# A change to a kernel

A Trainium2 kernel in raw Bass. Each change is traced through the code before it is run; then its result is given, and at the end why.

## The inputs

From the reference program:

~~~python
kernel_name = 'mk_flamingo_gated_d2_seqx_r4_679b9d'
~~~

The reference program's inputs, by name, type and shape:

~~~text
x: float32 [4, 1024, 256]
ctx_768: float32 [4, 77, 192]
g_xattn: float32 [2]
g_ffn: float32 [2]
L0_xattn_Wq: float32 [256, 256]
L0_xattn_bq: float32 [256]
L0_xattn_Wk: float32 [192, 256]
L0_xattn_bk: float32 [256]
L0_xattn_Wv: float32 [192, 256]
L0_xattn_bv: float32 [256]
L0_xattn_Wo: float32 [256, 256]
L0_xattn_bo: float32 [256]
L0_ffn_Wg: float32 [256, 8]
L0_ffn_W1: float32 [8, 256, 1024]
L0_ffn_b1: float32 [8, 1024]
L0_ffn_W2: float32 [8, 1024, 256]
L0_ffn_b2: float32 [8, 256]
L1_xattn_w_q: float32 [256, 1024]
L1_xattn_w_kv: float32 [192, 2048]
L1_xattn_w_out: float32 [1024, 256]
L1_xattn_b_out: float32 [256]
L1_ffn_W_in: float32 [256, 1024]
L1_ffn_b_in: float32 [1024]
L1_ffn_W_out: float32 [1024, 256]
L1_ffn_b_out: float32 [256]
~~~

## The kernel

This version passes the check below. Parts that the changes do not touch are left out, as marked.

~~~python
import itertools
from contextlib import ExitStack
import concourse.bass as bass
from concourse import mybir
F32 = mybir.dt.float32
BF16 = mybir.dt.bfloat16
I32 = mybir.dt.int32
I16 = mybir.dt.int16
U32 = mybir.dt.uint32
ALU = mybir.AluOpType
ACT = mybir.ActivationFunctionType
AX = mybir.AxisListType.X
RMAX = bass.bass_isa.ReduceOp.max
P = 128
B, N, D = 4, 1024, 256
KEYS, DC = 77, 192
TILES = B * N // P
TPB = N // P
KD = D // P
HEADS = 16
ROWS = HEADS * KEYS
RCH = -(-ROWS // P)
# ... lines 23 to 38 left out
def wait(eng, sem, value):
    if isinstance(value, int) and value <= 0:
        return
    eng.wait_ge(sem, value)
def counted(eng, value):
    return value if isinstance(value, int) else eng.snap(eng.to_reg(value))
class Mem:
    def __init__(self, nc, ctx, sems, tag):
        self.nc, self.ctx, self.sems, self.tag = nc, ctx, sems, tag
    def sb(self, name, shape, dt=F32):
        return self.ctx.enter_context(self.nc.sbuf_tensor(f"{self.tag}_{name}", shape, dt))
    def ps(self, name, shape, dt=F32):
        return self.ctx.enter_context(self.nc.psum_tensor(f"{self.tag}_{name}", shape, dt))
    def sem(self, name):
        self.sems.append(self.nc.alloc_semaphore(name=f"{self.tag}_{name}"))
        return self.sems[-1]
# ... lines 55 to 64 left out
def pieces_of(hpg):
    out = []
    for j, (a, z) in enumerate(SB):
        for g in range(HEADS // hpg):
            lo, hi = max(a, g * hpg), min(z, (g + 1) * hpg)
            if lo < hi:
                out.append((j, g, lo, hi))
    return out
def prologue(nc, io, C):
# ... lines 74 to 89 stand in the diff
            pool.memset(C.ones[:, :], 1.0).then_inc(ones_set, 1)
            pool.memset(C.half[:, :], -0.5).then_inc(ones_set, 1)
            pool.wait_ge(ones_set, 1)
            pool.affine_select(out=C.ident[:, :], in_=C.ident[:, :], compare_op=ALU.not_equal, fill=1.0, base=0,
                               pattern=[[-1, P]], channel_multiplier=1).then_inc(ident_set, 1)
# ... lines 95 to 101 stand in the diff
                    pe.wait_ge(copied, 2 * (b - 1))
                for k, (at, n) in enumerate(CTX_K):
                    pe.transpose(ps[0:n, b % 2, k * KEYS:(k + 1) * KEYS], ctx_rows[:, b, at:at + n],
                                 C.ident[0:KEYS, 0:KEYS]).then_inc(turned, 1)
        @block.vector
        def _(dve):
            dve.memset(C.ctxT[DC - P:DC - P + 1, 1, :, :], 1.0).then_inc(ones_row, 1)
            for b in range(B):
# ... lines 110 to 123 stand in the diff
    LANES = P // 32
    PAIR = 2 * KEYS
# ... lines 126 to 129 left out
    lanes = [[i for q in range(ng * j, ng * j + ng) for i, (c, qq, _) in enumerate(blocks) if qq == q] for j in range(LANES)]
    turns = [i for row in itertools.zip_longest(*lanes) for i in row if i is not None]
    scale = float(dh) ** -0.5
    ctx_rows = (P, DC - P + 1)
    RING, SKEW, NZ = 8, 3, 3
    with ExitStack() as ctx:
        m = Mem(nc, ctx, C.sems, "a0")
# ... lines 137 to 141 left out
        gbo = m.sb("gbo", [P, D])
        kT = m.sb("kT", [P, ng, B, KEYS])
# ... lines 144 to 149 stand in the diff
        kblk = m.sb("kblk", [P, 2, ng, PAIR])
        vmask4 = m.sb("vmask4", [P, RCH, 4])
# ... lines 152 to 160 left out
        xnT = m.sb("xnT", [P, KD, P])
# ... lines 162 to 166 left out
        pT = m.sb("pT", [P, RCH, P])
# ... lines 168 to 172 left out
        ps_p = m.ps("ps_p", [P, 2, 512])
        scores = ps_sc[:, :, 0:BANK].rearrange("p j (x k) -> p j x k", k=KEYS)
        ps_vo = m.ps("ps_vo", [P, 512])
        ps_x, ps_q = ps_xq[:, 0:D], ps_xq[:, D:2 * D]
# ... lines 177 to 182 stand in the diff
        x_stored = [m.sem(f"x_stored{i}") for i in range(2)]
        ahead_in = m.sem("ahead_in")
        piece_in = [m.sem(f"piece_in{i}") for i in range(2)]
        names = ("stats_done", "mean_done", "veps_done", "rstd_done", "shift_done", "xn_done", "turned_x", "xnT_done", "q_done",
                 "qT_done", "k_proj", "kT_done", "k_done", "v_proj", "v_rows_done", "v_done", "scores_done", "max_done", "mx_done", "z_done",
                 "zc_done", "exp_done", "sum_done", "rsum_done", "norm_done", "turned_p", "pT_done", "pv_done",
# ... lines 189 to 195 stand in the diff
        def has(T):
            return 0 <= T < TILES
        def load_projection(eng, dst, name, bias, sem):
            for k, (at, n) in enumerate(CTX_K):
                eng.dma_start(dst[0:n, k, :], w[name][at:at + n, :]).then_inc(sem, 16)
            eng.dma_start(dst[DC - P:DC - P + 1, 1, :], w[bias].unsqueeze(0)).then_inc(sem, 16)
        @block.sync
        def _(sp):
            def load(T, r):
                sp.dma_start(x[:, r, :], x_in[T * P:(T + 1) * P, :]).then_inc(x_loaded[r], 16)
            def load_ahead():
                for i in range(2):
                    sp.wait_ge(x_stored[i], 16 * AHEAD_ROWS // 2)
                sp.dma_start(ahead["x"][:, :, :], x_out[0:AHEAD_ROWS * P, :].rearrange("(t p) d -> p t d", p=P)).then_inc(ahead_in, 16)
            def load_ahead_weights(g):
                cols = slice(g * P, (g + 1) * P)
                for k, (at, n) in enumerate(CTX_K):
                    sp.dma_start(ahead["wkv"][0:n, g, k, :, :],
                                 w_next["wkv"].rearrange("c (o n) -> c o n", o=2)[at:at + n, :, cols]).then_inc(ahead_in, 16)
                sp.dma_start(ahead["wq"][:, g, :, :], w_next["wq"].rearrange("(k p) n -> p k n", p=P)[:, :, cols]).then_inc(ahead_in, 16)
                sp.dma_start(ahead["wo"][:, g, :], w_next["wo"][g * P:(g + 1) * P, :]).then_inc(ahead_in, 16)
            def store_values(pair):
                sp.wait_ge(s["v_rows_done"], pair + 1)
                for b in (2 * pair, 2 * pair + 1):
                    sp.dma_start(v_dram[b].rearrange("(h k) d -> k h d", h=HEADS),
                                 v_rows[:, b, :].rearrange("k (h d) -> k h d", h=HEADS)).then_inc(v_out[pair], 16)
            def load_values(pair):
                whole = (RCH - 1) * P
                sp.wait_ge(v_out[pair], 32)
                for b in (2 * pair, 2 * pair + 1):
                    sp.dma_start(v_flat[:, b, 0:RCH - 1, :], v_dram[b, 0:whole, :].rearrange("(c p) d -> p c d", p=P)
                                 ).then_inc(v_in[pair], 16)
                    sp.dma_start(v_flat[0:ROWS - whole, b, RCH - 1, :], v_dram[b, whole:ROWS, :]).then_inc(v_in[pair], 16)
# ... lines 229 to 234 stand in the diff
            def slot(T, t, b):
                if has(T):
                    wait(sp, s["hi_done"], 2 * (T - 1))
                    wait(sp, s["lo_done"], 2 * (T - 1))
                    sp.dma_start(stage[:, t % 2, 0, :],
                                 split["w1"].rearrange("e (c p) f -> (e c) p f", p=P)
                                 [bass.ds(b * (TPB // 2) + t // 2, 1), :, t % 2 * 512:(t % 2 + 1) * 512]
                                 .rearrange("o p f -> p (o f)")).then_inc(piece_in[t % 2], 16)
                    sp.dma_start(stage[:, t % 2, 1, :].rearrange("p (g d) -> p g d", d=D),
                                 split["w2"].rearrange("e (g p) d -> p (e g) d", p=P)
                                 [:, bass.ds(T * 2, 2), :]).then_inc(piece_in[t % 2], 16)
                if has(T - SKEW):
                    sp.wait_ge(s["xo_done"], T - SKEW + 1)
                    sp.dma_start(x_out[(T - SKEW) * P:(T - SKEW + 1) * P, :],
# ... lines 249 to 270 left out
        def _(pool):
# ... lines 272 to 293 left out
            for c in range(RCH):
                h0 = 2 * first_of[c]
# ... lines 296 to 301 stand in the diff
            def slot(T, t, b):
                u = t % 2
                if has(T + 2):
                    power(T + 2, u)
                if has(T):
# ... lines 307 to 309 left out
                    w1, w2 = split["w1s"], split["w2s"]
                    at, cols = T // 2, slice(u * 512, (u + 1) * 512)
                    pool.tensor_tensor(w1[:, at, 1, cols], stage[:, u, 0, :], w1[:, at, 0, cols],
# ... lines 313 to 326 left out
        def _(pe):
            def turn_x(T):
                pe.wait_ge(s["xn_done"], T + 1)
                wait(pe, s["qT_done"], T)
                for k in range(KD):
                    mm = pe.transpose(ps_x[:, k * P:(k + 1) * P], xn[:, k * P:(k + 1) * P], C.ident[:, :])
                mm.then_inc(s["turned_x"], 1)
            def turn_p(T, j):
                for c in range(4 * j, min(RCH, 4 * j + 4)):
                    n = min(P, ROWS - c * P)
                    mm = pe.transpose(ps_p[0:n, j % 2, c % 4 * P:(c % 4 + 1) * P], z[:, T % NZ, c * P:c * P + n], C.ident[:, :])
                mm.then_inc(s["turned_p"], 1)
            def keys(b0, b1, bank):
                for g in range(ng):
                    n = (b1 - b0) * KEYS
                    out = ps_p[:, 0, g * KEYS:(g + 1) * KEYS] if b1 == 1 else ps_p[:, bank + g, 0:n]
                    for k, rows in enumerate(ctx_rows):
# ... lines 344 to 346 left out
            def values(pair, bank):
                for b in (2 * pair, 2 * pair + 1):
                    for k, rows in enumerate(ctx_rows):
# ... lines 350 to 355 stand in the diff
            pe.wait_ge(queries_in, 32)
            def slot(T, t, b):
                u = t % 2
                if has(T):
                    pe.wait_ge(s["xnT_done"], T + 1)
                    for g in range(ng):
                        for k in range(KD):
# ... lines 363 to 371 stand in the diff
                        mm = pe.matmul(ps_o, attnT[:, g, :], wo[:, g, :], start=(g == 0), stop=(g == ng - 1))
                    mm.then_inc(s["o_done"], 1)
# ... lines 374 to 384 left out
                if has(T - 2):
# ... lines 386 to 388 left out
                    for j in range(2):
                        wait(pe, s["pT_done"], 3 * (T - 3) + 3 - j)
# ... lines 391 to 393 left out
                if has(T - 2):
                    pe.wait_ge(s["pT_done"], 3 * (T - 2) + 1)
# ... lines 396 to 401 left out
                    for i in turns:
                        c, q, half = blocks[i]
                        j, g = q // ng, q % ng
                        if c // 4 >= ready:
                            pe.wait_ge(s["pT_done"], 3 * (T - 2) + c // 4 + 1)
                            ready = c // 4 + 1
                        mine = [cc for cc, qq, _ in blocks if qq == q]
                        n = min(P, ROWS - c * P)
                        mm = pe.matmul(ps_v[32 * j:32 * j + 32, g * P:(g + 1) * P], vblk[0:n, bv % 2, c, half, :], pT[0:n, c, :],
# ... lines 411 to 418 stand in the diff
        @block.scalar
        def _(act):
            def normal(T, u, r):
                act.wait_ge(s["shift_done"], T + 1)
# ... lines 423 to 432 stand in the diff
            for g in range(ng):
                for k, (at, n) in enumerate(CTX_K):
                    act.dma_start(wv[0:n, k, :].rearrange("p (j g d) -> p g j d", j=LANES, g=ng)[:, g, :, :],
                                  w["wv"][at:at + n, g * P:(g + 1) * P].rearrange("p (j d) -> p j d", j=LANES)
                                  ).then_inc(weights_in, 16)
                act.dma_start(wv[DC - P:DC - P + 1, 1, :].rearrange("p (j g d) -> p g j d", j=LANES, g=ng)[:, g, :, :],
                              w["bv"].unsqueeze(0)[:, g * P:(g + 1) * P].rearrange("p (j d) -> p j d", j=LANES)
                              ).then_inc(weights_in, 16)
            act.dma_start(gbo[:, :], w["bo"].partition_broadcast(P)).then_inc(weights_in, 16)
            def v_copy(pair):
# ... lines 443 to 450 stand in the diff
                if has(T - 3):
                    act.wait_ge(s["pv_done"], T - 2)
                    wait(act, s["o_done"], T - 3)
                    act.activation(attnT[:, :, :].rearrange("p g t -> p (g t)"), ps_v, ACT.Copy).then_inc(s["attn_done"], 1)
                if has(T + 1):
                    normal(T + 1, 1 - u, (t + 1) % RING)
                if has(T):
                    act.wait_ge(s["q_done"], T + 1)
                    wait(act, s["scores_done"], T)
# ... lines 460 to 480 stand in the diff
                                                 ACT.Copy)
# ... lines 482 to 496 stand in the diff
            run(act, slot)
        @block.vector
        def _(dve):
# ... lines 500 to 512 left out
            def block_keys(b):
# ... lines 514 to 517 left out
                else:
# ... lines 519 to 523 left out
                    rows = ps_p[:, 0, 0:ng * KEYS].rearrange("p (g k) -> p g k", g=ng)
# ... lines 525 to 528 left out
            def block_values(b):
                dve.wait_ge(v_in[b // 2], 64)
                wait(dve, s["pv_done"], TPB * (b - 1))
# ... lines 532 to 537 left out
            def sums(T, v):
                dve.wait_ge(s["exp_done"], T + 1)
                dve.tensor_reduce(ssum[:, :], z[:, T % NZ, :].rearrange("p (h k) -> p h k", k=KEYS), AX,
                                  ALU.add).then_inc(s["sum_done"], 1)
# ... lines 542 to 554 stand in the diff
                u = t % 2
                if has(T + 2):
# ... lines 557 to 561 left out
                if t == 3 and b + 1 < B:
                    block_keys(b + 1)
                if t == 5 and b + 1 < B:
                    block_values(b + 1)
                if has(T - SKEW):
# ... lines 567 to 572 left out
                    dve.scalar_tensor_tensor(out=xo[:, v, :], in0=ps_o, scalar=C.gate[:, gate_col:gate_col + 1],
                                             in1=x[:, (t - SKEW) % RING, :], op0=ALU.mult,
                                             op1=ALU.add).then_inc(s["xo_done"], 1)
# ... lines 576 to 581 stand in the diff
                    sums(T - 1, (t - 1) % 2)
                if has(T):
# ... lines 584 to 588 left out
                    if has(T - NZ):
                        dve.wait_ge(s["turned_p"], 3 * (T - NZ + 1))
# ... lines 591 to 595 left out
def routing(nc, C, x1_dram, xn_dram, wg, w, folded, ahead):
    CH = 4
    NCH = TILES // CH
# ... lines 599 to 615 left out
    with ExitStack() as ctx:
        m = Mem(nc, ctx, C.sems, "route")
# ... lines 618 to 671 left out
        ps_x = m.ps("ps_x", [P, 2, 512])
# ... lines 673 to 682 left out
        C.rows_stored, C.row_chunks = xn_stored, NCH // 2
        x_in = [None] + [m.sem(f"x_in{b}") for b in range(1, NCH)]
# ... lines 685 to 689 left out
        block = ctx.enter_context(nc.Block())
# ... lines 691 to 703 left out
        def _(sp):
# ... lines 705 to 733 left out
            def load_x(b):
                sp.dma_start(rows(b), x1_v[b]).then_inc(x_in[b], 16)
# ... lines 736 to 770 left out
        def _(pool):
            pool.memset(lower[:, :], 1.0).then_inc(s["const_step"], 1)
            pool.iota(iota_i[:, :], pattern=[[1, P]], base=0, channel_multiplier=0).then_inc(s["const_step"], 1)
            pool.iota(token_i[:, :], pattern=[[P, TILES]], base=0, channel_multiplier=1).then_inc(s["const_step"], 1)
            pool.iota(rank_i[:, :], pattern=[[-1, E]], base=E, channel_multiplier=0).then_inc(s["const_step"], 1)
            pool.wait_ge(s["const_step"], 4)
            pool.affine_select(out=lower[:, :], in_=lower[:, :], compare_op=ALU.is_ge, fill=0.0, base=-1,
                               pattern=[[1, P]], channel_multiplier=-1).then_inc(s["const_step"], 1)
            pool.tensor_copy(iota[:, :], iota_i[:, :]).then_inc(s["const_step"], 1)
            pool.tensor_copy(token[:, :], token_i[:, :]).then_inc(s["const_step"], 1)
            pool.tensor_copy(rank[:, :], rank_i[:, :]).then_inc(s["const_step"], 1)
            for b in range(NCH):
                pool.wait_ge(s["veps_done"], b + 1)
                a = b * CH
                pool.tensor_tensor(rstd[:, a:a + CH], veps[:, a:a + CH], C.half[:, 0:CH],
                                   ALU.pow).then_inc(s["rstd_done"], 1)
            def times_tile(q, v):
                pool.wait_ge(s["high_done"], q + 1)
                tiles = iota[:, bass.ds(q * RI, RI)].unsqueeze(1).unsqueeze(3).broadcast_to((P, TOPK, RI, NSUB))
                pool.tensor_tensor(high_tok[:, v, :, :, 1, :], high_hot[:, v, :, :, :], tiles,
                                   ALU.mult).then_inc(s["tile_done"], 1)
            run_inversion(times_tile)
        @block.tensor
        def _(pe):
            def turn(i):
# ... lines 796 to 800 left out
                mm.then_inc(s["turned"], 1)
# ... lines 802 to 923 left out
        def _(act):
            def project(g):
                u = g % 2
                for i, (dst, n, by) in enumerate(((kT, B * KEYS, 1.0), (vT, B * KEYS, 1.0), (wqT, D, 64 ** -0.5))):
                    act.wait_ge(filled, proj_at[g] + i + 1)
                    act.activation(dst[:, u, :], ps_f[:, (proj_at[g] + i) % NF, 0:n], ACT.Copy, scale=by).then_inc(emptied, 1)
            def fold_keys(g):
                for k in range(KD):
                    wait(act, k_stored[k], 16 * g)
                    for i in range(2):
                        fill = out_at[g] + 2 * k + i
                        act.wait_ge(filled, fill + 1)
                        act.activation(kst[:, k, :, i * KEYS:(i + 1) * KEYS],
                                       ps_f[:, fill % NF, 0:B * KEYS].rearrange("p (b n) -> p b n", b=B),
                                       ACT.Copy).then_inc(emptied, 1)
            def fold_values(g):
                for q in range(4):
# ... lines 941 to 944 left out
                    act.activation(vst[0:KEYS, i, 2 * pair:2 * pair + 2, :].rearrange("p b d -> p (b d)"),
                                   ps_f[0:KEYS, fill % NF, :], ACT.Copy).then_inc(emptied, 1)
            def high(i):
                act.wait_ge(s["turned"], i + 1)
                wait(act, s["lT_done"], i // 2 - 1)
                act.activation(xT[:, i % 4, :], ps_x[:, i % 2, :], ACT.Copy).then_inc(s["xT_done"], 1)
            project(0)
            for q in range(QUADS + 2):
# ... lines 953 to 955 left out
                if 1 <= q <= QUADS:
                    act.wait_ge(s["lT_done"], q)
                    wait(act, s["logits_done"], q - 2)
                    act.activation(lT[:, (q - 1) % 2, :], ps_lT[:, 0:P], ACT.Copy).then_inc(s["lT_copied"], 1)
# ... lines 960 to 1003 left out
        def _(dve):
            def statistics(b):
                if b:
                    dve.wait_ge(x_in[b], 16)
# ... lines 1008 to 1050 left out
            dve.tensor_scalar(C.top[:, :, :], top[:, :, :], C.gate[:, 2:3], None, ALU.mult).then_inc(s["both_done"], 1)
# ... lines 1052 to 1127 left out
def experts(nc, C, xn_dram, y_dram, split, b1, b2, w_in, w_out, folded):
# ... lines 1129 to 1141 left out
    with ExitStack() as ctx:
        m = Mem(nc, ctx, C.sems, "exp")
# ... lines 1144 to 1164 left out
        ps_x = m.ps("ps_x", [P, 2, 512])
# ... lines 1166 to 1173 left out
        gathered = [[m.sem(f"gathered{v}_{u}") for u in range(SUB)] for v in range(2)]
# ... lines 1175 to 1177 left out
        C.slots_stored = stored
        block = C.block
# ... lines 1180 to 1185 left out
        def has(j):
            return 0 <= j < NST
# ... lines 1188 to 1194 left out
        def _(sp):
# ... lines 1196 to 1221 left out
            def store_job(n):
                sp.wait_ge(s["job_done"], n + 1)
                if n == OUT0 - 1:
# ... lines 1225 to 1229 left out
                    sp.dma_start(in_scales[:, :], folded["scales"].partition_broadcast(P)).then_inc(s["scale_in"], 16)
# ... lines 1231 to 1243 left out
            sp.dma_start(b2_all[:, :, :].rearrange("p e d -> p (e d)"),
                         b2.rearrange("e d -> (e d)").partition_broadcast(P)).then_inc(s["b2_in"], 16)
# ... lines 1246 to 1263 left out
        def _(pool):
            def step(j, v, n):
                if not has(j):
                    return
                if has(j - 2):
                    pool.wait_ge(s["turned_x"], j - 1)
                    for u in subs(j - 2):
                        pool.wait_ge(gathered[v][u], 16 * n)
                for u in subs(j):
                    for stored_rows in C.rows_stored:
                        pool.wait_ge(stored_rows, 16 * C.row_chunks)
                    at = C.token_of[:, sub_at(j) + u:sub_at(j) + u + 1]
                    pool.indirect_dma_start(out=xg[:, v, u, :], out_offset=None, in_=xn_dram[:, :],
                                            in_offset=bass.IndirectOffsetOnAxis(ap=at.bitcast(U32), axis=0)
                                            ).then_inc(gathered[v][u], 16)
            run(pool, step)
        @block.tensor
        def _(pe):
            def turn_x(j, v, n):
# ... lines 1283 to 1290 left out
                mm.then_inc(s["turned_x"], 1)
# ... lines 1292 to 1345 left out
        def _(act):
# ... lines 1347 to 1352 left out
            def step(j, v, n):
# ... lines 1354 to 1370 left out
                if SPLIT0 <= j < JOBS:
                    act.wait_ge(job_loaded[v], 16 * (n + 1))
                    wait(act, job_stored[v], outputs_before(j))
                    act.activation(job_hi[:, v, 0:PW], job_in[:, v, 0:PW], ACT.Copy).then_inc(s["job_high"], 1)
            run(act, step)
        @block.vector
        def _(dve):
# ... lines 1378 to 1472 left out
def folded_attention(nc, C, x1_dram, y_dram, x_out, folded, bo, gate_col, b_next, gate_next, b_in):
    RING, GR, LAST, AHEAD = 8, 4, 4, 4
    NSB = len(SB)
    with ExitStack() as ctx:
        m = Mem(nc, ctx, C.sems, "a1")
# ... lines 1478 to 1502 left out
        ps_x = m.ps("ps_x", [P, 512])
        ps_p = m.ps("ps_p", [P, 3, 512])
# ... lines 1505 to 1507 left out
        gathered = [[m.sem(f"gathered{r}_{c}") for c in range(TOPK)] for r in range(GR)]
# ... lines 1509 to 1517 left out
        C.attended, C.attended_stored = s, x_stored
        block = C.block
# ... lines 1520 to 1522 left out
        def has(T):
            return not isinstance(T, int) or 0 <= T < TILES
        @block.sync
        def _(sp):
            def load(T, r):
                sp.dma_start(x[:, r, :], x1_dram[bass.ds(T * P, P), :]).then_inc(x_loaded[r], 16)
# ... lines 1529 to 1549 left out
            for i, bias in enumerate((bo, b_next)):
                sp.dma_start(gbo[:, i, :], bias.partition_broadcast(P)).then_inc(bias_in, 16)
# ... lines 1552 to 1555 left out
            def slot(T, t, b):
                if has(T - 3):
                    sp.wait_ge(s["xob_done"], T - 2)
                    sp.dma_start(x_out[bass.ds((T - 3) * P, P), :], xob[:, (t - 3) % 2, :]).then_inc(x_stored[(t - 3) % 2], 16)
# ... lines 1560 to 1573 left out
        def _(pool):
# ... lines 1575 to 1593 left out
            for i, col in enumerate((gate_col, gate_next)):
                pool.tensor_scalar(gbo[:, i, :], gbo[:, i, :], C.gate[:, col:col + 1], None, ALU.mult).then_inc(gbo_done, 1)
# ... lines 1596 to 1622 left out
        def _(pe):
            def turn_x(T, u):
# ... lines 1625 to 1628 left out
                mm.then_inc(s["turned_x"], 1)
            turn_x(0, 0)
            def slot(T, t, b):
                u = t % 2
                if has(T - 2):
                    pe.wait_ge(s["norm_done"], T - 1)
                    for j, c0, c1, n in full:
# ... lines 1636 to 1640 left out
                        if c1 != RCH - 1:
                            mm.then_inc(s["turned_p"], 1)
# ... lines 1643 to 1672 left out
        def _(act):
            def high_x(T, u):
                act.wait_ge(s["turned_x"], T + 1)
                wait(act, s["scores_done"], NSB * (T - 1))
                act.activation(xhi[:, u, :, :].rearrange("p k t -> p (k t)"), ps_x[:, 0:D],
                               ACT.Copy).then_inc(s["xhi_done"], 1)
            high_x(0, 0)
            def slot(T, t, b):
                u = t % 2
                if has(T - 2):
                    wait(act, s["o_done"], T - 2)
                    for j, c0, c1, n in full:
                        if c0 < RCH - 1:
                            act.wait_ge(s["turned_p"], 3 * (T - 2) + j + 1)
# ... lines 1687 to 1708 left out
        def _(dve):
# ... lines 1710 to 1728 left out
            def ln(T, u, r):
                dve.wait_ge(s["rstd_done"], T + 1)
                wait(dve, s["turned_x"], T - 1)
# ... lines 1732 to 1815 left out
def ffn(nc, C, x3_dram, out_dram):
# ... lines 1817 to 1819 left out
    with ExitStack() as octx:
# ... lines 1821 to 1834 left out
        with ExitStack() as ctx:
            m = Mem(nc, ctx, C.sems, "f1")
# ... lines 1837 to 1847 left out
            ps_x = m.ps("ps_x", [P, 2, 2, 512])
# ... lines 1849 to 1853 left out
            block = C.block
# ... lines 1855 to 1862 left out
            def has(g):
                return not isinstance(g, int) or 0 <= g < NG
            @block.vector
            def _(dve):
# ... lines 1867 to 1877 left out
                def integers(g, v):
# ... lines 1879 to 1881 left out
                    for p in range(2):
                        dve.wait_ge(s["scaled"], g * 2 + p + 1)
                        wait(dve, s["turned"], g * 2 + p - 3)
# ... lines 1885 to 1913 left out
            def _(pe):
# ... lines 1915 to 1919 left out
                def step(g, v):
                    if has(g):
                        for p in range(2):
# ... lines 1923 to 1928 left out
                            mm.then_inc(s["turned"], 1)
# ... lines 1930 to 1944 left out
            def _(act):
                def step(g, v):
                    if has(g):
                        wait(act, s["h_done"], (g - 1) * FCH)
                        for p in range(2):
                            act.wait_ge(s["turned"], g * 2 + p + 1)
                            act.activation(xhi[:, v, :, p * 2 * P:(p + 1) * 2 * P],
                                           ps_x[:, v, p, :].rearrange("p (k t) -> p k t", k=KD), ACT.Copy).then_inc(s["hi_done"], 1)
                    if has(g - 1):
                        for f in range(FCH):
                            act.wait_ge(s["h_done"], (g - 1) * FCH + f + 1)
                            act.activation(hid[:, f, bass.ds((g - 1) * GT, GT)], ps_h[:, f % 4, :], ACT.Gelu,
                                           bias=C.b_in[:, f:f + 1], scale=in_step[:, f:f + 1]).then_inc(s["gelu_done"], 1)
                act.activation(warm[:, :], C.half[:, 0:1], ACT.Gelu)
                act.wait_ge(s["step"], 5)
                for stored in C.attended_stored:
                    act.wait_ge(stored, 16 * TILES // 2)
                act.wait_ge(C.attended["w_loaded"], 48)
                run(act, step)
        with ExitStack() as ctx:
            m = Mem(nc, ctx, C.sems, "f3")
# ... lines 1966 to 1975 left out
            x_in = [m.sem(f"x_in{i}") for i in range(2)]
            stored = [m.sem(f"stored{v}") for v in range(2)]
            block = C.block
# ... lines 1979 to 1982 left out
            def has(g):
                return 0 <= g < NG
# ... lines 1985 to 1991 left out
            def _(sp):
                def load(g, v):
                    sp.dma_start(x[:, v, :, :], x3_v[g]).then_inc(x_in[v], 16)
                sp.wait_ge(C.rounded, 2 * 4)
                load(0, 0)
                load(1, 1)
                def step(g, v, n):
                    if has(g - 1):
                        for r in range(G):
                            sp.wait_ge(s["y_done"], (g - 1) * G + r + 1)
                            sp.dma_start(out_dram[(g - 1) * GT + r * P:(g - 1) * GT + (r + 1) * P, :], y[:, 1 - v, r, :]).then_inc(stored[1 - v], 16)
                        if has(g + 1):
                            load(g + 1, 1 - v)
                run(sp, step)
                for v in range(2):
                    sp.wait_ge(stored[v], 16 * G * NG // 2)
            @block.scalar
            def _(act):
                def scale(g, i):
                    part = group(g, *ACT_PARTS[i])
                    act.activation(part, part, ACT.Identity, bias=magic[:, 0:1],
                                   scale=h_scale[:, 0:1]).then_inc(s["scaled_act"], 1)
                def high(g, v, f):
                    if f < DVE_F:
                        act.wait_ge(s["scaled_dve"], g + 1)
                    else:
                        act.wait_ge(s["scaled_act"], len(ACT_PARTS) * g + (1 if f < ACT_PARTS[0][1] else 2))
                    if f == 0 and has(g - 2):
                        act.wait_ge(s["o_done"], g - 1)
                    act.activation(hhi[:, v, f, :], integer(g, f), ACT.Copy,
                                   scale=out_step[:, f:f + 1]).then_inc(s["hi_done"], 1)
                act.wait_ge(s["magic_set"], 1)
                scale(0, 0)
                def step(g, v, n):
                    if not has(g):
                        return
                    for f in range(FCH):
                        if g == 0 and f == 2:
                            scale(0, 1)
                        high(g, v, f)
                        if has(g + 1) and f == 2:
                            scale(g + 1, 0)
                        if has(g + 1) and f == 5:
                            scale(g + 1, 1)
                run(act, step)
            @block.vector
            def _(dve):
                def scale(g):
                    part = group(g, 0, DVE_F)
                    dve.tensor_scalar(part, part, h_scale[:, 0:1], MAGIC, ALU.mult, ALU.add).then_inc(s["scaled_dve"], 1)
                def low(g, v, f):
                    dve.wait_ge(s["hi_done"], g * FCH + f + 1)
                    if f == 0 and has(g - 2):
                        dve.wait_ge(s["o_done"], g - 1)
                    dve.scalar_tensor_tensor(out=hlo[:, v, f, :], in0=integer(g, f), scalar=out_step[:, f:f + 1],
                                             in1=hhi[:, v, f, :], op0=ALU.mult, op1=ALU.subtract).then_inc(s["lo_done"], 1)
                def residual(g, w, r, n):
                    if r == 0:
                        dve.wait_ge(s["o_done"], g + 1)
                        dve.wait_ge(x_in[w], 16 * n)
                    if has(g - 2):
                        dve.wait_ge(stored[w], 16 * G * (n - 1))
                    dve.scalar_tensor_tensor(out=y[:, w, r, :], in0=ps[:, w, r, 0:D], scalar=C.gate[:, 3:4],
                                             in1=x[:, w, r, :], op0=ALU.mult, op1=ALU.add).then_inc(s["y_done"], 1)
                dve.memset(magic[:, :], MAGIC).then_inc(s["magic_set"], 1)
                scale(0)
                def step(g, v, n):
                    for f in range(FCH):
                        if has(g):
                            low(g, v, f)
                            if has(g + 1) and f == 5:
                                scale(g + 1)
                        if has(g - 1) and 2 <= f < 2 + G:
                            residual(g - 1, 1 - v, f - 2, n + v)
                run(dve, step)
            @block.tensor
            def _(pe):
                def step(g, v, n):
                    if not has(g):
                        return
                    for f in range(FCH):
                        pe.wait_ge(s["hi_done"], g * FCH + f + 1)
                        for r in range(G):
                            if f == 0 and has(g - 2):
                                pe.wait_ge(s["y_done"], (g - 2) * G + r + 1)
                            pe.matmul(ps[:, v, r, 0:D], hhi[:, v, f, r * P:(r + 1) * P], C.wo_q[:, f, :],
                                      start=(f == 0), stop=False)
                        pe.wait_ge(s["lo_done"], g * FCH + f + 1)
                        for r in range(G):
                            mm = pe.matmul(ps[:, v, r, 0:D], hlo[:, v, f, r * P:(r + 1) * P], C.wo_q[:, f, :],
                                           start=False, stop=(f == FCH - 1))
                    mm.then_inc(s["o_done"], 1)
                run(pe, step)
class Consts:
    pass
def program(nc, io, out):
    x1_dram, x3_dram, xn_dram = (nc.dram_tensor(n, (B * N, D), F32).ap() for n in ("x1", "x3", "xn2"))
    y_dram = nc.dram_tensor("y_slots", (NSUB * P, D), F32).ap()
    cols = B * KD * ROWS
# ... lines 2091 to 2094 left out
    v_dram = nc.dram_tensor("v_heads", (B, ROWS, D // HEADS), F32).ap()
    x_dram = io["x"].rearrange("b n d -> (b n) d")
    out_dram = out.rearrange("b n d -> (b n) d")
    with ExitStack() as ctx:
        C = Consts()
        C.sems = []
        m = Mem(nc, ctx, C.sems, "all")
        C.ident = m.sb("ident", [P, P])
        C.ones = m.sb("ones", [P, P])
        C.half = m.sb("half", [P, TPB])
        C.gate = m.sb("gate", [P, 4])
        C.ctxT = m.sb("ctxT", [P, 2, B, KEYS])
        C.top = m.sb("top", [P, TOPK, TILES])
        C.slots = m.sb("slots", [P, TOPK, TILES], I32)
        C.expert = m.sb("expert", [P, NST], I32)
# ... lines 2110 to 2116 stand in the diff
                     "w1s": mm.sb("w1s", [P, E * KD, 2, F], BF16), "w2s": mm.sb("w2s", [P, E * FCH, 2 * D], BF16)}
            w0 = {"wq": io["L0_xattn_Wq"], "bq": io["L0_xattn_bq"], "wk": io["L0_xattn_Wk"], "bk": io["L0_xattn_bk"],
                  "wv": io["L0_xattn_Wv"], "bv": io["L0_xattn_bv"], "wo": io["L0_xattn_Wo"], "bo": io["L0_xattn_bo"]}
            w1 = {"wq": io["L1_xattn_w_q"], "wkv": io["L1_xattn_w_kv"], "wo": io["L1_xattn_w_out"]}
            with ExitStack() as front:
# ... lines 2122 to 2128 stand in the diff
            experts(nc, C, xn_dram, y_dram, split, io["L0_ffn_b1"], io["L0_ffn_b2"], io["L1_ffn_W_in"],
                    io["L1_ffn_W_out"], folded)
        C.wi_q = m.sb("wi_q", [P, KD, F], BF16)
        C.wo_q = m.sb("wo_q", [P, FCH, D], BF16)
        C.b_in = m.sb("b_in", [P, FCH])
        C.xn4 = m.sb("xn4", [P, TILES, D])
        C.xn4_max = m.sb("xn4_max", [P, TILES])
        folded_attention(nc, C, x1_dram, y_dram, x3_dram, folded, io["L1_xattn_b_out"], 1, io["L1_ffn_b_out"], 3,
                         io["L1_ffn_b_in"])
        ffn(nc, C, x3_dram, out_dram)
_INS = ["x", "ctx_768", "g_xattn", "g_ffn", "L0_xattn_Wq", "L0_xattn_bq", "L0_xattn_Wk", "L0_xattn_bk", "L0_xattn_Wv",
# ... lines 2140 to 2142 left out
def kernel(**inputs):
# ... lines 2144 to 2148 left out
    arrays, io = {}, {}
    for name in _INS:
        a = _np.ascontiguousarray(inputs[name])
        arrays[f"in_{name}_dram"] = a
        io[name] = nc.dram_tensor(f"in_{name}_dram", a.shape, _mybir.dt.from_np(a.dtype), kind="ExternalInput").ap()
# ... lines 2154 to 2157 left out
~~~

## The check

Each version is built for the chip and then run in the instruction-level simulator with its race detector on. The run must end, and the outputs must be finite and agree with the reference within bounds. A version can fail by a data race, a semaphore race, a deadlock, NaN or inf, wrong values, a read of memory that it has not written, or a refusal by the build. The simulator fills memory that was never written with NaN and refuses most reads of bytes that still belong to an earlier tile. The race detector takes semaphore waits and drains, with what follows from them, as order. Queue order serves between TensorE's matmuls and transposes, except in the row-tile case below; on another engine it does not order a compute instruction's write after an earlier compute instruction's read, whatever the distance. It also counts as data races, when nothing orders them, two engines on one PSUM bank and 32-partition quadrant, reads included; two matmuls from different row tiles of one tiling mode into one bank and quadrant; and two Pool instructions in which different Q7 cores both read or both write the same 16 partitions, the cores being counted from each operand's start partition. A wait on an engine's compute instruction covers its earlier compute instructions. Most reads of SBUF or PSUM bytes last written under another tensor's name are refused, padding included.

## Change 1, to the kernel above

~~~diff
--- before.py
+++ after.py
@@ -74,16 +74,14 @@
     with ExitStack() as ctx:
         m = Mem(nc, ctx, C.sems, "pro")
         ctx_rows = m.sb("ctx_rows", [KEYS, B, DC])
-        g_row = m.sb("g_row", [P, 4])
         ps = m.ps("ps", [P, 2, 512])
         loaded, ones_set, ident_set, turned, copied = (m.sem(x) for x in ("loaded", "ones", "ident", "turned", "copied"))
-        tanh_done, ones_row = m.sem("tanh_done"), m.sem("ones_row")
-        block = ctx.enter_context(nc.Block())
+        ones_row = m.sem("ones_row")
+        C.ctx_copied, C.ones_row = copied, ones_row
+        block = C.block
         @block.sync
         def _(sp):
             sp.dma_start(ctx_rows[:, :, :], io["ctx_768"].rearrange("b k d -> k b d")).then_inc(loaded, 16)
-            sp.dma_start(g_row[:, 0:2], io["g_xattn"].partition_broadcast(P)).then_inc(loaded, 16)
-            sp.dma_start(g_row[:, 2:4], io["g_ffn"].partition_broadcast(P)).then_inc(loaded, 16)
         @block.gpsimd
         def _(pool):
             pool.memset(C.ident[:, :], 0.0).then_inc(ones_set, 1)
@@ -95,7 +93,7 @@
             pool.wait_ge(ones_set, 3)
         @block.tensor
         def _(pe):
-            pe.wait_ge(loaded, 48)
+            pe.wait_ge(loaded, 16)
             pe.wait_ge(ident_set, 1)
             for b in range(B):
                 if b >= 2:
@@ -110,14 +108,7 @@
                 dve.wait_ge(turned, 2 * (b + 1))
                 for k, (at, n) in enumerate(CTX_K):
                     dve.tensor_copy(C.ctxT[0:n, k, b, :], ps[0:n, b % 2, k * KEYS:(k + 1) * KEYS]).then_inc(copied, 1)
-            dve.wait_ge(copied, 2 * B)
-            dve.wait_ge(ones_row, 1)
-        @block.scalar
-        def _(act):
-            act.wait_ge(loaded, 48)
-            act.activation(C.gate[:, :], g_row[:, :], ACT.Tanh).then_inc(tanh_done, 1)
-            act.wait_ge(tanh_done, 1)
-def attention(nc, C, x_in, x_out, w, gate_col, split, v_dram, ahead, w_next):
+def attention(nc, C, x_in, x_out, w, gate_col, split, v_dram, ahead, w_next, g_in):
     hpg = 8
     ng = HEADS // hpg
     dh = P // hpg
@@ -144,6 +135,7 @@
         v_rows = split["w1s"][0:KEYS, E * KD - 1, :, :].rearrange("p c f -> p (c f)").bitcast(F32).rearrange("p (b d) -> p b d", b=B)
         v_flat = split["w1s"][:, E * KD - 2, :, :].rearrange("p c f -> p (c f)").bitcast(F32)[:, 0:B * RCH * dh].rearrange(
             "p (b c d) -> p b c d", b=B, c=RCH)
+        g_row = m.sb("g_row", [P, 4])
         kmask8 = m.sb("kmask8", [P, hpg])
         kmask = m.sb("kmask", [P, 2])
         vmask = m.sb("vmask", [P, RCH, HEADS])
@@ -177,6 +169,7 @@
         ps_v, ps_o = ps_vo[:, 0:D], ps_vo[:, D:2 * D]
         keys_in, weights_in, gbo_done = m.sem("keys_in"), m.sem("weights_in"), m.sem("gbo_done")
         queries_in = m.sem("queries_in")
+        gates_in, tanh_done = m.sem("gates_in"), m.sem("tanh_done")
         v_out = [m.sem(f"v_out{i}") for i in range(B // 2)]
         v_in = [m.sem(f"v_in{i}") for i in range(B // 2)]
         x_loaded = [m.sem(f"x_loaded{i}") for i in range(RING)]
@@ -189,7 +182,7 @@
                  "attn_done", "o_done", "xo_done", "xb_done", "mask_step", "kmask_done", "limit_set", "hi_done", "lo_done")
         s = {n: m.sem(n) for n in names}
         N_WEIGHTS = 8
-        block = ctx.enter_context(nc.Block())
+        block = C.block
         def run(eng, slot):
             for T in range(TILES + SKEW):
                 slot(T, T % TPB, T // TPB)
@@ -229,6 +222,8 @@
             load(0, 0)
             load_projection(sp, wk, "wk", "bk", keys_in)
             load(1, 1)
+            for i in range(2):
+                sp.dma_start(g_row[:, 2 * i:2 * i + 2], g_in[i].partition_broadcast(P)).then_inc(gates_in, 16)
             sp.dma_start(wo[:, :, :], w["wo"].rearrange("(g p) n -> p g n", p=P)).then_inc(weights_in, 16)
             for r in range(2, RING - SKEW):
                 load(r, r)
@@ -296,6 +291,7 @@
                 n = min(4, HEADS - h0)
                 pool.tensor_copy(vmask4[:, c, 0:n], vmask[:, c, h0:h0 + n]).then_inc(s["mask_step"], 1)
             pool.wait_ge(weights_in, 16 * N_WEIGHTS)
+            pool.wait_ge(tanh_done, 1)
             pool.tensor_scalar(gbo[:, :], gbo[:, :], C.gate[:, gate_col:gate_col + 1], None,
                                ALU.mult).then_inc(gbo_done, 1)
             pool.wait_ge(gbo_done, 1)
@@ -350,6 +346,8 @@
                         mm = pe.matmul(ps_p[0:KEYS, bank, b % 2 * D:(b % 2 + 1) * D], C.ctxT[0:rows, k, b, :],
                                        wv[0:rows, k, :], start=(k == 0), stop=(k == 1))
                 mm.then_inc(s["v_proj"], 1)
+            pe.wait_ge(C.ctx_copied, 2 * B)
+            pe.wait_ge(C.ones_row, 1)
             pe.wait_ge(keys_in, 16 * 3)
             keys(0, 1, 0)
             turn_x(0)
@@ -363,9 +361,6 @@
                             mm = pe.matmul(ps_q[:, g * P:(g + 1) * P], wq[:, k, g * P:(g + 1) * P], xnT[:, k, :],
                                            start=(k == 0), stop=(k == KD - 1))
                     mm.then_inc(s["q_done"], 1)
-                if T == 0:
-                    pe.wait_ge(weights_in, 16 * N_WEIGHTS)
-                    values(0, 1)
                 if has(T - 3):
                     pe.wait_ge(s["attn_done"], T - 2)
                     for g in range(ng):
@@ -411,8 +406,10 @@
                                        start=(c == mine[0]), stop=(c == mine[-1]))
                     mm.then_inc(s["pv_done"], 1)
                 if T == 0:
+                    pe.wait_ge(weights_in, 16 * N_WEIGHTS)
+                    values(0, 1)
+                if T == 1:
                     values(1, 0)
-                if T == 1:
                     pe.wait_ge(s["v_rows_done"], 2)
                     keys(1, B, 0)
             run(pe, slot)
@@ -423,10 +420,6 @@
                 wait(act, s["turned_x"], T)
                 act.activation(xn[:, :], x[:, r, :], ACT.Identity, scale=rstd[:, u:u + 1],
                                bias=shift[:, u:u + 1]).then_inc(s["xn_done"], 1)
-            def turned(T):
-                act.wait_ge(s["turned_x"], T + 1)
-                wait(act, s["q_done"], T)
-                act.activation(xnT[:, :, :].rearrange("p k t -> p (k t)"), ps_x, ACT.Copy).then_inc(s["xnT_done"], 1)
             act.dma_start(wq[:, :, :], w["wq"].rearrange("(k p) n -> p k n", p=P)).then_inc(queries_in, 16)
             with nc.allow_non_contiguous_dma(reason="a short bias, one element to a partition"):
                 act.dma_start(bq[:, :], w["bq"].rearrange("(g p) -> p g", p=P)).then_inc(queries_in, 16)
@@ -443,8 +436,9 @@
                 act.wait_ge(s["v_proj"], pair + 1)
                 act.activation(v_rows[:, 2 * pair:2 * pair + 2, :].rearrange("p b d -> p (b d)"),
                                ps_p[0:KEYS, 1 - pair, :], ACT.Copy).then_inc(s["v_rows_done"], 1)
+            act.wait_ge(gates_in, 32)
+            act.activation(C.gate[:, :], g_row[:, :], ACT.Tanh).then_inc(tanh_done, 1)
             normal(0, 0, 0)
-            turned(0)
             act.wait_ge(queries_in, 32)
             def slot(T, t, b):
                 u = t % 2
@@ -460,21 +454,22 @@
                     for g in range(ng):
                         ins = act.activation(qT[:, g, :], ps_q[:, g * P:(g + 1) * P], ACT.Identity, bias=bq[:, g:g + 1])
                     ins.then_inc(s["qT_done"], 1)
-                if T == 0:
-                    v_copy(0)
                 if has(T - 1):
                     zt = z[:, (T - 1) % NZ, :]
                     act.wait_ge(s["z_done"], T)
                     act.activation(zt, zt, ACT.Relu, scale=-1.0).then_inc(s["zc_done"], 1)
                     act.wait_ge(s["zc_done"], T)
                     act.activation(zt, zt, ACT.Exp, scale=-scale).then_inc(s["exp_done"], 1)
+                if has(T - 2):
+                    wait(act, s["pv_done"], T - 2)
+                    act.wait_ge(s["turned_p"], 3 * (T - 2) + 1)
+                    act.activation(pT[:, 0:4, :].rearrange("p c t -> p (c t)"), ps_p[:, 0, :], ACT.Copy).then_inc(s["pT_done"], 1)
                 if has(T):
                     act.wait_ge(piece_in[u], 32 * (T // 2 + 1))
                     act.activation(split["w1s"][:, T // 2, 0, u * 512:(u + 1) * 512],
                                    stage[:, u, 0, :], ACT.Copy).then_inc(s["hi_done"], 1)
                 if has(T - 2):
-                    wait(act, s["pv_done"], T - 2)
-                    for j in range(3):
+                    for j in range(1, 3):
                         act.wait_ge(s["turned_p"], 3 * (T - 2) + j + 1)
                         if j < 2:
                             ins = act.activation(pT[:, 4 * j:4 * j + 4, :].rearrange("p c t -> p (c t)"), ps_p[:, j, :],
@@ -482,15 +477,14 @@
                         else:
                             ins = act.activation(pT[:, RCH - 2:RCH, :].rearrange("p c t -> p (c t)"), ps_p[:, 0, 0:2 * P], ACT.Copy)
                         ins.then_inc(s["pT_done"], 1)
-                if has(T + 1):
-                    turned(T + 1)
                 if has(T):
                     act.activation(split["w2s"][:, 2 * T:2 * T + 2, 0:D],
                                    stage[:, u, 1, :].rearrange("p (g d) -> p g d", d=D),
                                    ACT.Copy).then_inc(s["hi_done"], 1)
                 if T == 0:
+                    v_copy(0)
+                if T == 1:
                     v_copy(1)
-                if T == 1:
                     act.wait_ge(s["k_proj"], 2)
                     act.activation(kT[:, :, 1:B, :].rearrange("p g b k -> p g (b k)"), ps_p[:, 0:ng, 0:(B - 1) * KEYS],
                                    ACT.Copy).then_inc(s["kT_done"], 1)
@@ -542,13 +536,19 @@
                 dve.wait_ge(s["sum_done"], T + 1)
                 wait(dve, s["norm_done"], T - 1)
                 dve.reciprocal(rsum[:, v, :], ssum[:, :]).then_inc(s["rsum_done"], 1)
+            def turned(T):
+                dve.wait_ge(s["turned_x"], T + 1)
+                wait(dve, s["q_done"], T)
+                dve.tensor_copy(xnT[:, :, :].rearrange("p k t -> p (k t)"), ps_x).then_inc(s["xnT_done"], 1)
             ln_stats(0, 0, 0, 0)
             ln_mean(0, 0)
             ln_shift(0, 0)
             ln_stats(1, 1, 1, 0)
             ln_mean(1, 1)
             block_keys(0)
+            turned(0)
             ln_shift(1, 1)
+            dve.wait_ge(tanh_done, 1)
             dve.memset(limit[:, :], CLAMP / scale).then_inc(s["limit_set"], 1)
             dve.wait_ge(s["limit_set"], 1)
             def slot(T, t, b):
@@ -576,6 +576,8 @@
                 if has(T):
                     dve.wait_ge(s["scores_done"], T + 1)
                     dve.tensor_reduce(mx[:, :].rearrange("p (j x) -> p j x", j=LANES), scores, AX, ALU.max).then_inc(s["max_done"], 1)
+                if has(T + 1):
+                    turned(T + 1)
                 if has(T + 2):
                     ln_shift(T + 2, u)
                 if has(T - 1):
@@ -2110,7 +2112,6 @@
         C.token_of = m.sb("token_of", [P, NSUB], I32)
         C.wi_step = m.sb("wi_step", [P, FCH])
         C.wo_step = m.sb("wo_step", [P, FCH])
-        prologue(nc, io, C)
         with ExitStack() as moe:
             mm = Mem(nc, moe, C.sems, "moe")
             split = {"w1": io["L0_ffn_W1"], "w2": io["L0_ffn_W2"],
@@ -2122,7 +2123,9 @@
                 fm = Mem(nc, front, C.sems, "front")
                 ahead = {"wkv": fm.sb("wkv", [P, 2, 2, 2, P]), "wq": fm.sb("wq", [P, 2, KD, P]), "wo": fm.sb("wo", [P, 2, D]),
                          "x": fm.sb("x", [P, AHEAD_ROWS, D])}
-                attention(nc, C, x_dram, x1_dram, w0, 0, split, v_dram, ahead, w1)
+                with nc.Block() as C.block:
+                    prologue(nc, io, C)
+                    attention(nc, C, x_dram, x1_dram, w0, 0, split, v_dram, ahead, w1, (io["g_xattn"], io["g_ffn"]))
                 clear_semaphores(nc, C)
                 routing(nc, C, x1_dram, xn_dram, io["L0_ffn_Wg"], w1, folded, ahead)
             C.block = ctx.enter_context(nc.Block())
~~~

### Trace

1. Inventory, in the diff's order.
   - Prologue: `g_row`, its two DMAs, the Tanh and the final DVE waits go. `ctx_rows` and `ps` stay under the local ExitStack. `block = C.block`. The PE wait on `loaded` drops from 48 to 16.
   - Attention declarations: `g_row` [P,4] is added, with semaphores `gates_in` and `tanh_done`, and the block becomes `C.block`.
   - SP: two gate DMAs. Pool: a wait on `tanh_done`.
   - PE: waits on `ctx_copied` 8 and `ones_row` 1. `values(0, 1)` moves to the end of slot 0 and `values(1, 0)` to slot 1 (ps_p banks 1 and 0).
   - ACT: `turned` is removed, Tanh added, the first pT copy moved ahead of the w1s copy, and both v_copy calls moved later.
   - DVE: `turned` is added as a tensor_copy from ps_x to xnT, plus a `tanh_done` wait.
   - Program: prologue and attention share one Block, inside `front`.

2. Gate path. SP issues `g_row[:, 2 * i:2 * i + 2]` for i=0 and 1, giving gates_in 16 + 16 = 32. ACT does `act.wait_ge(gates_in, 32)`, so both pairs of columns have landed. Tanh writes all of C.gate and increments tanh_done. Pool waits for it before scaling gbo. DVE waits for it before any slot, so the xo read of C.gate is covered. Later stages are behind the end of the block. Columns 0:2 come from g_xattn and 2:4 from g_ffn, as before. The gate path closes.

3. Prologue counts. `loaded` now has one DMA, so 16 is its full count. Transposes increment `turned` twice per b, and the last DVE wait is 8. Copies give `copied` 2*4 = 8. PE waits for `pe.wait_ge(C.ctx_copied, 2 * B)` and ones_row 1 before the first `keys(0, 1, 0)`. C.ctxT is therefore complete before the projections. C.ident was ordered by ident_set on PE. Pool itself waits for ones_set 3 before it goes on to C.half. These close.

4. PSUM reuse. Prologue `ps` holds two banks and is released when prologue returns, so attention's PSUM tensors can take the same banks. PE writes the new ones only after ctx_copied 8, when DVE has read the last transpose. The first ACT and DVE reads of PSUM follow PE increments issued after that wait. No bank meets two engines at that handover.

5. xnT on DVE. Initially `turned(0)` waits turned_x 1. PE's turn_x(0) follows keys(0,1,0), whose consumer block_keys(0) stands before turned(0) on DVE. turn_x(0) needs xn_done 1, from `normal(0, 0, 0)`, which needs shift_done 1, from ln_shift(0, 0) earlier on DVE. There is no cycle.
   Middle trip T=5: turned(6) waits turned_x 7 and q_done 6. PE's turn_x(6) waits qT_done 6 (ACT has read ps_q) and xn_done 7. ACT's normal(6) in slot 5 waits shift_done 7, given by ln_shift(6) in DVE slot 4. q for tile 6 waits xnT_done 7.
   ps_x and ps_q share one bank: ACT's ps_q read finishes before turn_x(6), and DVE reads ps_x only after that, so ACT and DVE never meet there. The last call is T=14, turned(15). A PSUM source with an SBUF fp32 output is legal on VectorE.

6. Values and pT. values(0,1) at slot 0 raises v_proj to 1, and v_copy(0) reads bank 1. values(1,0) at slot 1 raises it to 2, and v_copy(1) reads bank 0 and raises v_rows_done to 2. PE then passes `pe.wait_ge(s["v_rows_done"], 2)` before keys(1, B, 0) writes banks 0 and 1. For pT at T=2, ACT waits turned_p 1, 2, 3 in turn, and the pT_done increments keep their order 1, 2, 3. PE's second write of bank 0 waits pT_done, and bank 0 is copied first. Does SP store pair 1 in slot 0, ahead of slot 1's piece DMA, which ACT awaits before v_copy(1)? The place of the store_values calls is left out, so this stays undecided.

7. SBUF released by prologue. `ctx_rows = m.sb("ctx_rows", [KEYS, B, DC])` takes 4*192*4 = 3072 bytes in each partition. It is entered on prologue's own `with ExitStack() as ctx:`, so it is freed when prologue returns. Attention then allocates at the same level of the same `front` scope, so its first 3072 bytes are those of ctx_rows. Before the change, the end of prologue's own Block stood between the two uses. Now `with nc.Block() as C.block:` encloses both, and the removed block end took its ordering with it.

8. Which attention tensors lie there, and who writes them? The declarations in lines 137 to 141 are left out. They stand before `gbo`, and the later printed ones include kT, g_row and the masks. The weights wq, wk, wv, wo and bq must be declared somewhere. wq and wk cost 2*256*4 = 2048 bytes each, so two of them cover the 3072 bytes. gbo itself is 1024 bytes and also written by an early DMA. The exact name is unseen, but nearly all candidates near the start are filled by a DMA at once.

9. Are those writes held back? ACT's first instructions are the DMAs `act.dma_start(wq[:, :, :], ...)`, then bq, wv and gbo, and none waits on `loaded`, `turned` or `copied`. SP issues ctx_rows, then `load(0, 0)`, `load_projection(sp, wk, ...)`, the gates and wo, again with no wait printed among them. The ordering of attention after the prologue that the change adds sits only on PE. It protects PE's reads of ctxT and the reuse of PSUM, not a DMA issued from SP or ACT.

10. Could queue order serve? The Trainium skill states (DMA: Bandwidth & Descriptors) that two DMAs through the same engine are not ordered in their writes, and that nothing orders DMAs across the 16 engines. A wk write from SP after ctx_rows is therefore unordered with it, and a wq write from ACT even more so. PE's transposes read ctx_rows after `loaded` 16 and ident_set, while the weight DMA may be landing. Nothing leads from `turned` back to ACT or SP before those issues. Both a write against a write and a write against a read lie open on the same bytes.

11. Weighing. The gate path, the PSUM handover and the moved xnT copy hold, and value staging has one unseen placement. The SBUF overlap is met first, in the opening microseconds. The same overlap could also appear as PE reading ctx_rows bytes last written under a weight's name, but the unordered DMA accesses come before that. The remaining doubt is the left-out declaration order. The forecast is a data race between ctx_rows and an early attention load.

Verdict before the run: it fails with a data race (chance of passing: 22 in 100).

### Result

The version failed with a data race.

~~~text
RaceCondition: Single-core race (core 0)
WRITE(a0_wq) without proper synchronization with prior op WRITE(pro_ctx_rows) that updates pro_loaded to 16, but this WRITE only waited on pro_loaded >= 0. Both are SDMA packets (numbered per (queue, engine) ring, over the whole run, in the order their producers registered them): prior is packets on HWDGE queue of SP (qSPDynamicHW) engines 0,1,2,3,4,5,6,7,8,9,10 (#0 on engine 0); current is packets on HWDGE queue of Activation (qActDynamicHW) engines 0,1,2,3,4,5,6,7,8,9,10,11,12,13,14,15 (#0 on engine 0): different DMA queues, and nothing but a waited semaphore orders packets across queues. Re [cut]
Prior Instruction I-52 :  SP DMACopy out=[dt.float32@pro_ctx_rows_set:[[768, 77], [192, 4], [1, 192]]] in=[dt.float32@in_ctx_768_dram_set:[[192, 77], [14784, 4], [1, 192]]] queue=qSPDynamicHW mode=Copy oob_is_err=True cce_op=AluOpType.bypass single_packet=False ant_dge_precooked=True  update:S[pro_loaded]+=16
Current Instruction I-2582 : ACT DMACopy out=[dt.float32@a0_wq_set:[[512, 128], [256, 2], [1, 256]]] in=[dt.float32@in_L0_xattn_Wq_dram_set:[[256, 128], [32768, 2], [1, 256]]] queue=qActDynamicHW mode=Copy oob_is_err=True cce_op=AluOpType.bypass single_packet=False ant_dge_precooked=True  update:S[a0_queries_in]+=16
~~~

## Trying a fix

Steps 7 to 10 found this: I-2582, ACT's unwaited a0_wq write, overlaps pro_ctx_rows from SP's I-52, with pro_loaded waited only to 0. The message is cut. The repair gives ctx_rows bytes attention does not reuse early: a w1s block first filled at T=16, costing no SBUF.

~~~diff
--- before.py
+++ after.py
@@ -71,8 +71,9 @@
                 out.append((j, g, lo, hi))
     return out
-def prologue(nc, io, C):
+def prologue(nc, io, C, split):
     with ExitStack() as ctx:
         m = Mem(nc, ctx, C.sems, "pro")
-        ctx_rows = m.sb("ctx_rows", [KEYS, B, DC])
+        ctx_rows = split["w1s"][0:KEYS, E * KD // 2, :, :].rearrange("p c f -> p (c f)").bitcast(F32)[:, 0:B * DC].rearrange(
+            "p (b d) -> p b d", b=B)
         ps = m.ps("ps", [P, 2, 512])
         loaded, ones_set, ident_set, turned, copied = (m.sem(x) for x in ("loaded", "ones", "ident", "turned", "copied"))
@@ -2125,5 +2126,5 @@
                          "x": fm.sb("x", [P, AHEAD_ROWS, D])}
                 with nc.Block() as C.block:
-                    prologue(nc, io, C)
+                    prologue(nc, io, C, split)
                     attention(nc, C, x_dram, x1_dram, w0, 0, split, v_dram, ahead, w1, (io["g_xattn"], io["g_ffn"]))
                 clear_semaphores(nc, C)
~~~

The weight DMAs no longer share bytes with ctx_rows. Its 3072 bytes fit the 4096-byte w1s block, apart from v_rows and v_flat, and ACT overwrites it only after waits on PE work issued behind the transposes. No SBUF is added. The risks are an alias of the same block in left-out lines, and the unseen place of store_values, which could still deadlock after the moved v_copy(1). Passing is more likely than not. Chance of passing: 75 in 100.

The patched version passed the check.

The run confirms that moving `ctx_rows` off the bytes of the early loads removes the race; the patched version was not run on a chip. The deadlock over `store_values` feared in the forecast did not occur. This cures the fault and adds no wait; the shared Block stays. It gives up only the freedom to fill that `w1s` block before the transposes. Pool also writes bytes of that block at T=16, through `w1[:, at, 1, cols]`; the lines just before that write, 307 to 309, are left out, so its order rests on them and on the passing run.

## Why change 1 failed

The message and the DMA page of the Trainium skill give the rule: across queues only a waited semaphore orders DMA writes. Before the change, the end of prologue's own `nc.Block()` stood between every access to `ctx_rows` and attention's loads, and prologue was called outside the `moe` and `front` scopes. A chip could be harmed too: the loads can overwrite one another, or wq can overwrite rows before PE transposes them (damage not run).

The trace in hindsight. The forecast was right, by the real cause. Steps 7, 9 and 10 decided it. Step 5 is false in "The last call is T=14, turned(15)": TILES is 4·1024/128 = 32, so the last call is T=30, `turned(31)`. Step 8 rested on left-out declarations; the message settles it. Step 6 left the place of the `store_values` calls open; the patched version keeps that code and passes, so the simulator meets no hang there. The read hazard of step 10, PE's transposes against the weight load, has the same overlap and is gone in the patched version.

To carry over. When two phases are merged into one Block, list each tensor freed by the first phase and check that every write to the reused bytes is ordered after all accesses to the old tensor, for example by a semaphore wait, an explicit drain or a chain of them; a wait on PE does not hold a DMA that ACT or SP issues without waiting for anything behind it.
